# A change to a kernel

A Trainium2 kernel in raw Bass. Each change is traced through the code before it is run; then its result is given, and at the end why.

## The inputs

From the reference program:

~~~python
kernel_name = 'mk_seq_preln_d1_jaxref_r8_92be91'
_drawn_inputs = setup_inputs
def setup_inputs(seed: int=0):
    np.random.seed(seed)
    _w = jnp.asarray
    def _L0_attn_setup():
        import jax, jax.numpy as jnp
        import numpy as np
        B, L, D = (2, 256, 256)
        H, HK = (32, 8)
        HD = D // H
        W = 128
        key = jax.random.key(seed)
        ks = jax.random.split(key, 5)
        s = 1.0 / np.sqrt(D).astype(np.float32)
        return {'x': jax.random.normal(ks[0], (B, L, D), jnp.float32), 'wq': jax.random.normal(ks[1], (D, D), jnp.float32) * s, 'wk': jax.random.normal(ks[2], (D, HK * HD), jnp.float32) * s, 'wv': jax.random.normal(ks[3], (D, HK * HD), jnp.float32) * s, 'wo': jax.random.normal(ks[4], (D, D), jnp.float32) * s}
    _L0_attn_in = _L0_attn_setup()
    def _L0_ffn_setup():
        import jax, jax.numpy as jnp
        import numpy as np
        E, TOPK, H, I, NSH = (8, 2, 256, 640, 2)
        B, S = (2, 128)
        key = jax.random.key(seed)
        ks = jax.random.split(key, 8)
        sc = 0.02
        return {'x': jax.random.normal(ks[0], (B, S, H), dtype=jnp.float32), 'w_router': jax.random.normal(ks[1], (E, H), dtype=jnp.float32), 'wg': jax.random.normal(ks[2], (E, I, H), dtype=jnp.float32) * sc, 'wu': jax.random.normal(ks[3], (E, I, H), dtype=jnp.float32) * sc, 'wd': jax.random.normal(ks[4], (E, H, I), dtype=jnp.float32) * sc, 'sg': jax.random.normal(ks[5], (NSH, I, H), dtype=jnp.float32) * sc, 'su': jax.random.normal(ks[6], (NSH, I, H), dtype=jnp.float32) * sc, 'sd': jax.random.normal(ks[7], (NSH, H, I), dtype=jnp.float32) * sc}
    _L0_ffn_in = _L0_ffn_setup()
    _d = {'L0_attn_x': _L0_attn_in['x'], 'L0_attn_wq': _L0_attn_in['wq'], 'L0_attn_wk': _L0_attn_in['wk'], 'L0_attn_wv': _L0_attn_in['wv'], 'L0_attn_wo': _L0_attn_in['wo'], 'L0_ffn_w_router': _L0_ffn_in['w_router'], 'L0_ffn_wg': _L0_ffn_in['wg'], 'L0_ffn_wu': _L0_ffn_in['wu'], 'L0_ffn_wd': _L0_ffn_in['wd'], 'L0_ffn_sg': _L0_ffn_in['sg'], 'L0_ffn_su': _L0_ffn_in['su'], 'L0_ffn_sd': _L0_ffn_in['sd']}
    _x0 = _d['L0_attn_x']
    _d['L0_attn_x'] = jax.random.normal(jax.random.fold_in(jax.random.key(seed), 1), (2, 1024, 256), dtype=_x0.dtype)
    del _x0
    return _d
def setup_inputs(seed=0):
    import zlib
    import numpy as np
    out = dict(_drawn_inputs(seed))
    spreads = {}
    factors = {'L0_ffn_w_router': 3.41, 'L0_ffn_wg': 2.991, 'L0_ffn_wu': 2.963, 'L0_ffn_wd': 2.961}
    for name, (base, spread) in spreads.items():
        noise = np.random.default_rng([zlib.crc32(name.encode()), seed]).standard_normal(out[name].shape)
        drawn = base * np.exp(spread * noise) if base else spread * noise
        out[name] = jnp.asarray(drawn.astype(out[name].dtype))
    for name, factor in factors.items():
        out[name] = (out[name] * factor).astype(out[name].dtype)
    return out
~~~

## The kernel

This version passes the check below. Parts that the changes do not touch are left out, as marked.

~~~python
from contextlib import ExitStack
import numpy as np
import concourse.bass as bass
from concourse import mybir
P = 128
B, L, D = 2, 1024, 256
T = B * L
NT = T // P
H, KV, HD = 32, 8, 8
REP = H // KV
BAND = 128
E, TOPK, I, NSH = 8, 2, 640, 2
KD = D // P
KI = I // P
NC = 4
CT = T // NC
TPC = CT // P
NG = B * KV
# ... lines 19 to 27 left out
NTILE = TOPK * T // P + E
NSLOT = NTILE * P
ALU = mybir.AluOpType
ACT = mybir.ActivationFunctionType
AX = mybir.AxisListType.X
F32 = mybir.dt.float32
BF16 = mybir.dt.bfloat16
I32 = mybir.dt.int32
U32 = mybir.dt.uint32
ds = bass.ds
QC, KT = L // 512, L // P
UNITS = QC * KT
# ... lines 40 to 43 left out
FIRST = 1
# ... lines 45 to 51 left out
    qc, kt = divmod(u, KT)
# ... lines 53 to 62 left out
def build(nc, x, wq, wk, wv, wo, wr, wexp, wsh, out):
    q_scr = nc.dram_tensor("q_scr", [PARTS, NG, HD, REP * L], BF16).ap()
# ... lines 65 to 72 stand in the diff
            return ctx.enter_context(nc.sbuf_tensor(name, shape, dt))[tuple(slice(None) for _ in shape)]
# ... lines 74 to 80 stand in the diff
        rstd = sb("rstd", [P, TPC])
        wo_sb = sb("wo_sb", [P, KD, D])
        wr_sb = sb("wr_sb", [P, KD, E])
        logits = sb("logits", [P, NT, E])
# ... lines 85 to 96 stand in the diff
        onesb = sb("onesb", [P, P], BF16)
        WEXP = KD * 2 * I + KI * D
        arena = sb("arena", [P, E * WEXP])
        top = [0]
        def carve(n):
            a = arena[:, top[0]:top[0] + n]
            top[0] += n
            assert top[0] <= E * WEXP, top[0]
            return a
        wshare = sb("wshare", [P, NSH, WEXP])
        prob = carve(RING * 512).rearrange("p (c q) -> p c q", c=RING)
        ring_end = top[0]
        top[0] = 0
        xn1 = carve(2 * TPC * D).rearrange("p (s t d) -> p s t d", s=2, d=D)
        x1T = carve(2 * KD * CT).rearrange("p (s k t) -> p s k t", s=2, k=KD)
# ... lines 112 to 127 stand in the diff
        wv_sb = carve(KD * KV * HD).rearrange("p (k n) -> p k n", k=KD)
        vaug = carve(NG * KT * 32).rearrange("p (g t c) -> p g t c", g=NG, t=KT)
# ... lines 130 to 137 stand in the diff
        norms = carve(NC)
        norm = carve(1)
        norm_row = carve(6)
        flag = carve(1).bitcast(I32)
# ... lines 142 to 149 stand in the diff
            n = int(np.prod(shape))
            a = wshare[:, :, :].rearrange("p j n -> p (j n)")[:, top_w[0]:top_w[0] + n]
            top_w[0] += n
            assert top_w[0] <= NSH * WEXP
            return a
        xsb = carve_w(2, D).rearrange("p (s d) -> p s d", s=2)
        xsT = carve_w(2, KD, P).rearrange("p (s k t) -> p s k t", s=2, k=KD)
        gact = carve_w(2, I).rearrange("p (s i) -> p s i", s=2)
# ... lines 158 to 172 stand in the diff
        s_ready, s_free, masked, p_free, acc_free = (sem(n) for n in ("s_ready", "s_free", "masked", "p_free", "acc_free"))
        v_staged = sem("v_staged")
# ... lines 175 to 190 stand in the diff
        a_sq, a_norm, u_norm, u_top, u_root, u_row, u_bias, u_flag = (sem(n) for n in (
            "a_sq", "a_norm", "u_norm", "u_top", "u_root", "u_row", "u_bias", "u_flag"))
# ... lines 193 to 199 stand in the diff
        QK_STORE = 16 * 3
        STACK_IN = 16 * 2 * PARTS
        PAIR_IN = STACK_IN + 16
        block = ctx.enter_context(nc.Block())
        def wait_apart(eng, what, value):
            eng.wait_ge(what, value)
            eng.sem_inc(apart, 1)
        def layernorm(eng, src, dst, base, n0, xn_done, round_):
            n = n0
            for t in range(TPC):
                nc.vector.bn_stats(stats[:, t, :], src(t)).then_inc(dve_step, 1)
                n += 1
            for t in range(TPC):
                wait_apart(eng, dve_step, base + n0 + t + 1)
                nc.vector.bn_aggr(meanvar[:, t, :], stats[:, t, :]).then_inc(dve_step, 1)
                n += 1
            eng.wait_ge(dve_step, base + n)
            nc.vector.tensor_scalar(rstd[:, :], meanvar[:, :, 1], EPS, None, ALU.add).then_inc(ln_var, 1)
# ... lines 218 to 220 left out
            eng.wait_ge(dve_step, base + n)
# ... lines 222 to 227 left out
            last.then_inc(xn_done, 1)
            return n
# ... lines 230 to 236 stand in the diff
                             x[b * L:(b + 1) * L, :].rearrange("(t p) d -> p t d", p=P)).then_inc(x_half[b], 16)
            for dst, w in ((wq_sb, wq), (wk_sb, wk), (wv_sb, wv), (wo_sb, wo), (wr_sb, wr)):
                sp.dma_start(dst, w.rearrange("(k p) n -> p k n", p=P)).then_inc(w_in, 16)
            for j in range(NSH):
                sp.dma_start(wshare[:, j, :], wsh[j]).then_inc(wsh_in, 16)
            sp.wait_ge(zero_ready, 1)
            for n in range(2):
# ... lines 244 to 252 stand in the diff
                    for m in range(3):
                        sp.wait_ge(a_p2, (b * QC + qc) * 3 + m + 1)
                        rows = (q_rows[:, ds(b * (H * HD) + m * P, P), qc * CT:(qc + 1) * CT] if m < 2 else
                                k_scr[:, ds(b * (KV * HD), KV * HD), qc * CT:(qc + 1) * CT])
                        r = P if m < 2 else KV * HD
                        sp.dma_start(rows.rearrange("a r t -> r a t"), parts[0:r, qc, m, :, :]).then_inc(qk_stored[qc], 16)
            for qc in range(QC):
                sp.wait_ge(qk_stored[qc], B * QK_STORE + FIRST)
            sp.wait_ge(shift_stored, 32 + FIRST)
            sp.wait_ge(const, N_CONST)
            def load_stack(n, s, sems):
                for r in range(PARTS):
                    sp.dma_start(qst[r * 24:(r + 1) * 24, s, :, :],
                                 q_scr[:, ds(n, 1)].rearrange("a o d x -> (o a) d x")).then_inc(sems, 16)
# ... lines 267 to 270 left out
            with sp.If(sp.value_load(flag[0:1, 0:1], min_val=0, max_val=1) > 0):
# ... lines 272 to 278 left out
                sp.wait_ge(m_scores, NG * REP * KT + FIRST)
            def load_pair(n, s):
                load_stack(n, s, st_in[s])
                sp.dma_start(qst[ROWS:ROWS + SHIFT_ROWS, s, :, :],
                             shift_scr[ds(n, 1)].rearrange("o a (h t) q -> (o a) h (t q)", h=REP)).then_inc(st_in[s], 16)
            def store_acc(n, qc):
                sp.wait_ge(acc_free, n * QC + (2 + qc + 1))
                for h in range(REP):
                    sp.dma_start(o_scr[qc, ds(n, 1), h, :, :].rearrange("o r t -> (o r) t"),
                                 osb[32 * h:32 * h + 2 * HD, qc, :]).then_inc(o_stored[qc], 16)
# ... lines 289 to 295 left out
                    store_acc(n, 1)
            load_pair(0, 0)
# ... lines 298 to 344 stand in the diff
            def step(ins):
                n[0] += 1
# ... lines 347 to 349 left out
            nc.gpsimd.affine_select(out=ident[:, :], in_=ident[:, :], compare_op=ALU.not_equal, fill=1.0, base=0,
                                    pattern=[[-1, P]], channel_multiplier=1).then_inc(first_const, 1)
            nc.gpsimd.memset(zero[:, :], 0.0).then_inc(zero_ready, 1)
            step(nc.gpsimd.memset(headsum[:, :, :], 1.0))
            for w, rows in enumerate((REP * HD, HD)):
                step(nc.gpsimd.affine_select(out=headsum[:, w, :], in_=headsum[:, w, :], compare_op=ALU.is_ge, fill=0.0,
                                             base=0, pattern=[[-rows, 32]], channel_multiplier=1))
                nc.gpsimd.affine_select(out=headsum[:, w, :], in_=headsum[:, w, :], compare_op=ALU.is_ge, fill=0.0,
                                        base=rows - 1, pattern=[[rows, 32]], channel_multiplier=-1) \
                    .then_inc(first_const, 1)
            step(nc.gpsimd.memset(vaug[:, :, :, :], 0.0))
            nc.gpsimd.memset(vaug[:, :, :, HD:2 * HD], 1.0).then_inc(first_const, 1)
            nc.gpsimd.memset(qst[:, :, :, :].bitcast(F32), 0.0).then_inc(const, 1)
            nc.gpsimd.memset(kst[:, :, :], 1.0).then_inc(const, 1)
            nc.gpsimd.memset(ones_row[:, :], 1.0).then_inc(const, 1)
            step(nc.gpsimd.memset(before[:, :], 1.0))
            nc.gpsimd.affine_select(out=before[:, :], in_=before[:, :], compare_op=ALU.is_gt, fill=0.0, base=0,
                                    pattern=[[1, P]], channel_multiplier=-1).then_inc(const, 1)
# ... lines 368 to 374 stand in the diff
            wide = (2 * KT - 1) * P
            step(nc.gpsimd.memset(bandmask[:, :], MASKED))
            step(nc.gpsimd.affine_select(out=bandmask[:, :], in_=bandmask[:, :], compare_op=ALU.is_gt, fill=0.0,
                                         base=(KT - 1) * P, pattern=[[-1, wide]], channel_multiplier=1))
            nc.gpsimd.affine_select(out=bandmask[:, :], in_=bandmask[:, :], compare_op=ALU.is_ge, fill=0.0,
                                    base=BAND - (KT - 1) * P, pattern=[[1, wide]], channel_multiplier=-1) \
                .then_inc(band_ready, 1)
            with pool.Fori(0, NG) as n_:
                for u in range(UNITS):
                    for qt, own in masked_tiles(u):
                        wait_apart(pool, s_free, n_ * NGR + (2 + last_group(u) + 1))
                        c0 = u * REP % RING
                        ap = prob[:, c0:c0 + REP, qt * P:(qt + 1) * P]
                        last = nc.gpsimd.affine_select(
# ... lines 389 to 415 stand in the diff
            def root(n):
                act.wait_ge(ln_var, n)
# ... lines 418 to 437 left out
            act.sem_inc(p_free, UNITS)
            with act.Fori(0, NG) as n:
                for k, (c, m) in enumerate(GROUPS):
                    back, u = freed_by(k)
                    act.wait_ge(p_free, n * UNITS + (UNITS * (1 - back) + u + 1))
# ... lines 443 to 445 left out
                        bias=shift_by[:, 0:1], scale=SCALE).then_inc(s_free, 1)
            def x2_out(c):
# ... lines 448 to 459 stand in the diff
                        x2_out(c + 1)
            root(NC + 1)
            x2_out(0)
            with act.Fori(0, NC - 1) as c:
# ... lines 464 to 469 stand in the diff
                nc.scalar.copy(xsT[:, p, :, :], ps[:, 7, 0:D].rearrange("p (k t) -> p k t", k=KD)).then_inc(e_xT, 1)
            def gate(j, p):
# ... lines 472 to 482 left out
            gate(NTILE - 1, 1)
        @block.vector
        def _(dve):
# ... lines 486 to 491 stand in the diff
            dve.wait_ge(first_const, N_FIRST)
            with dve.Fori(0, B) as b:
                for qc in range(QC):
# ... lines 495 to 497 left out
                for qc in range(QC):
                    c = b * QC + qc
                    dve.wait_ge(a_v, c + 1)
                    nc.vector.tensor_copy(vaug[:, ds(b * KV, KV), qc * TPC:(qc + 1) * TPC, 0:HD],
                                          ps[:, 5, 0:TPC * KV * HD].rearrange("p (t g d) -> p g t d", t=TPC, g=KV)) \
                        .then_inc(a_vsb, 1)
                    for m in range(3):
                        r = P if m < 2 else KV * HD
                        dve.wait_ge(a_p0, c * 3 + m + 1)
                        nc.vector.tensor_tensor(rem[0:r, qc, m, :], ps[0:r, 2 + m, :], parts[0:r, qc, m, 0, :],
                                                ALU.subtract).then_inc(a_rem, 1)
# ... lines 509 to 534 left out
            base = NC * A_DVE
# ... lines 536 to 557 left out
            def pair_out(g, s, more):
                for qc in range(QC):
                    dve.wait_ge(p_free, g * UNITS + (UNITS + (qc + 1) * KT))
                    dve.wait_ge(o_stored[qc], g * (16 * REP) + FIRST)
                    nc.vector.tensor_copy(osb[:, qc, :], ps[:, 6 + qc, :]).then_inc(acc_free, 1)
                if more:
                    stage_values(g + 2, s)
            stage_values(0, 0)
            stage_values(1, 1)
# ... lines 567 to 574 stand in the diff
            def normalize(c):
                dve.wait_ge(c_in, c * 64 + 64)
                nc.vector.reciprocal(denom, denom).then_inc(dve_step, 1)
                dve.wait_ge(dve_step, c * C_DVE + (first_base + 1))
                nc.vector.tensor_tensor(numer, numer, denom, ALU.mult).then_inc(c_oT, 1)
            def new_rows(c):
                n = 1
                for t in range(TPC):
                    dve.wait_ge(c_proj, c * 2 + (t // 2 + 1 + FIRST))
                    nc.vector.tensor_tensor(x_rows(c, t), x_rows(c, t), ps[:, 6 + t // 2, t % 2 * D:(t % 2 + 1) * D],
# ... lines 585 to 591 stand in the diff
            def xT_copy(c):
                dve.wait_ge(c_tp, c + 1)
                dve.wait_ge(c_xT, c * KD + KD)
                nc.vector.tensor_copy(xTc, ps[:, 6:8, :]).then_inc(c_xTc, 1)
            def logits_out(c):
                dve.wait_ge(c_lg, c + 1)
                nc.vector.tensor_scalar(logits[:, ds(c * TPC, TPC), :],
# ... lines 599 to 613 stand in the diff
                        xT_copy(c + 1)
                    if more and q == 6:
# ... lines 616 to 631 stand in the diff
                count[0] += 1
                ins.then_inc(dve_step, 1)
# ... lines 634 to 640 stand in the diff
                link(nc.vector.tensor_scalar(score, rt[:, 0], 1.0, None, ALU.add))
                link(nc.vector.reciprocal(score, score))
                def best(s, m, one):
# ... lines 644 to 652 left out
                nc.vector.tensor_copy(selb[:, :, :], sel).then_inc(r_sel, 1)
# ... lines 654 to 657 left out
            def place():
                dve.wait_ge(r_rank, 1)
# ... lines 660 to 663 left out
                for sh in (1, 2, 4, 8):
                    link(nc.vector.tensor_copy(scan[1 - a][:, 0:sh], scan[a][:, 0:sh]))
                    link(nc.vector.tensor_tensor(scan[1 - a][:, sh:NT], scan[a][:, sh:NT], scan[a][:, 0:NT - sh], ALU.add))
                    a = 1 - a
                link(nc.vector.tensor_tensor(pre, scan[a], total, ALU.subtract))
# ... lines 669 to 675 stand in the diff
                a = 0
                for sh in (1, 2, 4):
                    link(nc.vector.tensor_copy(ends[1 - a][:, 0:sh], ends[a][:, 0:sh]))
                    link(nc.vector.tensor_tensor(ends[1 - a][:, sh:E], ends[a][:, sh:E], ends[a][:, 0:E - sh], ALU.add))
                    a = 1 - a
                link(nc.vector.tensor_tensor(start, ends[a], ntile, ALU.subtract))
# ... lines 682 to 698 stand in the diff
                                        ps[:, 0:3, :].rearrange("p b n -> p (b n)")[:, I:2 * I], ALU.mult) \
                    .then_inc(e_hid, 1)
            def hT_out(j, p):
# ... lines 702 to 729 stand in the diff
            pe.wait_ge(w_in, 16 * 5)
            with pe.Fori(0, B) as b:
                for qc in range(QC):
# ... lines 733 to 739 left out
                    pe.wait_ge(a_xT, c * KD + KD)
# ... lines 741 to 826 left out
            def project(c):
                pe.wait_ge(c_oT, c + 1)
                pe.wait_ge(c_lsb, c + FIRST)
                for t in range(TPC):
# ... lines 831 to 834 left out
                    if t % 2:
                        last.then_inc(c_proj, 1)
            def transpose_rows(c):
                pe.wait_ge(c_xn, c + 1)
# ... lines 839 to 850 left out
            def ranks():
                pe.wait_ge(r_sel, 1)
# ... lines 853 to 858 stand in the diff
                for half in range(2):
                    for k in range(KD):
                        o = k * 2 * I + half * I + (q % KI) * P
# ... lines 862 to 875 stand in the diff
            def shared(c, more):
                for q in range(STEPS):
                    shared_up(c, q)
                    if more and q == 1:
                        project(c + 1)
# ... lines 881 to 893 stand in the diff
            pe.wait_ge(wsh_in, 16 * NSH)
            with pe.Fori(0, NC - 1) as c:
                shared(c, True)
# ... lines 897 to 904 stand in the diff
                pe.wait_ge(e_in[p], half * 16 + 16)
# ... lines 906 to 908 left out
                last.then_inc(e_tx, 1)
            PIECES = [(n0, min(512, 2 * I - n0)) for n0 in range(0, 2 * I, 512)]
            def routed_up(j, p, e, pieces, done):
                if not done:
                    pe.wait_ge(e_xT, j + 1 + FIRST)
                    pe.wait_ge(e_hid, j + FIRST)
# ... lines 915 to 957 left out
_OUT = ((B, L, D), "float32")
def kernel(**inputs):
# ... lines 960 to 976 left out
    }
# ... lines 978 to 984 stand in the diff
~~~

## The check

Each version is built for the chip and then run in the instruction-level simulator with its race detector on. The run must end, and the outputs must be finite and agree with the reference within bounds. A version can fail by a data race, a semaphore race, a deadlock, NaN or inf, wrong values, a read of memory that it has not written, or a refusal by the build. The simulator fills memory that was never written with NaN and refuses most reads of bytes that still belong to an earlier tile.

## Change 1, to the kernel above

~~~diff
--- before.py
+++ after.py
@@ -65,8 +65,7 @@
     k_scr = nc.dram_tensor("k_scr", [PARTS, NG * HD, L], BF16).ap()
     shift_scr = nc.dram_tensor("shift_scr", [NG, SHIFT_ROWS, REP * KT, P], BF16).ap()
     o_scr = nc.dram_tensor("o_scr", [QC, NG, REP, 2 * HD, CT], F32).ap()
-    slots_in = nc.dram_tensor("slots_in", [NSLOT, D], F32).ap()
-    slots_out = nc.dram_tensor("slots_out", [NSLOT, D], F32).ap()
+    xn_scr = nc.dram_tensor("xn_scr", [T + P, D], F32).ap()
     ctx = ExitStack()
     with ctx:
         def sb(name, shape, dt=F32):
@@ -74,7 +73,7 @@
         def sem(name):
             return ctx.enter_context(nc.semaphore(name))
         xres = sb("xres", [P, NT, D])
-        xn2 = sb("xn2", [P, NT, D])
+        x2T = sb("x2T", [P, KD, T])
         ident = sb("ident", [P, P])
         stats = sb("stats", [P, TPC, 6])
         meanvar = sb("meanvar", [P, TPC, 2])
@@ -85,12 +84,21 @@
         rt = sb("rt", [P, 10, NT, E])
         per_t = sb("per_t", [P, 8, NT])
         per_e = sb("per_e", [P, 6, E])
-        slot_ix = sb("slot_ix", [P, TOPK, NT], I32)
+        from_tile = sb("from_tile", [P, NT, NTILE + 1])
+        token_less_T = sb("token_less_T", [P, NT])
+        slot_w = sb("slot_w", [P, NTILE])
+        slot_from = sb("slot_from", [P, NTILE], I32)
+        slot_to = sb("slot_to", [P, NTILE], I32)
+        slot_f = sb("slot_f", [P, NTILE])
+        row_no = sb("row_no", [P, NTILE])
+        column = sb("column", [P, P])
+        now_from = sb("now_from", [P, 2], I32)
+        now_to = sb("now_to", [P, 2], I32)
         cmp = sb("cmp", [P, NTILE, E])
         tile_ef = sb("tile_ef", [P, NTILE])
         tile_e = sb("tile_e", [P, NTILE], I32)
         steps = sb("steps", [P, NTILE])
-        steps128 = sb("steps128", [P, NT])
+        tile_starts = sb("tile_starts", [P, NTILE + 1])
         prio = sb("prio", [P, NT, E])
         selb = sb("selb", [P, NT, E], BF16)
         before = sb("before", [P, P], BF16)
@@ -112,16 +120,19 @@
         rem = carve(2 * 3 * CT).rearrange("p (s m t) -> p s m t", s=2, m=3)
         parts = carve(2 * 3 * PARTS * CT // 2).bitcast(BF16).rearrange("p (s m a t) -> p s m a t", s=2, m=3, a=PARTS)
         assert top[0] <= ring_end
-        FAR = 4
-        HR = 5
+        FAR = 6
+        HR = 3
         top[0] = FAR * WEXP
         numer = carve(KD * CT).rearrange("p (k t) -> p k t", k=KD)
         denom = carve(KD * CT).rearrange("p (k t) -> p k t", k=KD)
         xnc = carve(TPC * D).rearrange("p (t d) -> p t d", d=D)
         xTc = carve(KD * CT).rearrange("p (k t) -> p k t", k=KD)
-        x2T = carve(KD * T).rearrange("p (k t) -> p k t", k=KD)
         hsh = carve(HR * CT).rearrange("p (s t) -> p s t", s=HR)
         gsh = carve(2 * CT).rearrange("p (s t) -> p s t", s=2)
+        last_hsh = x2T[:, 0, 0:HR * CT].rearrange("p (s t) -> p s t", s=HR)
+        last_gsh = xres[:, 0:TPC, :].rearrange("p t d -> p (t d)").rearrange("p (s t) -> p s t", s=2)
+        pos_hot = xres[:, TPC:3 * TPC, :].rearrange("p t d -> p (t d)").rearrange("p (t q) -> p t q", t=NT)
+        tile_hot = x2T[:, 1, 0:2 * NT * NTILE].rearrange("p (t v j) -> p t v j", t=NT, v=2)
         top[0] = ring_end
         wq_sb = carve(KD * D).rearrange("p (k n) -> p k n", k=KD)
         wk_sb = carve(KD * KV * HD).rearrange("p (k n) -> p k n", k=KD)
@@ -130,8 +141,11 @@
         vst = carve(2 * KT * 32).rearrange("p (s t c) -> p s t c", s=2, t=KT)
         qst = carve(2 * REP * L // 2).bitcast(BF16).rearrange("p (s h q) -> p s h q", s=2, h=REP)
         kst = carve(2 * L // 2).bitcast(BF16).rearrange("p (s k) -> p s k", s=2)
+        assert top[0] <= FAR * WEXP
+        top[0] = FAR * WEXP
         bandmask = carve((2 * KT - 1) * P)
         maxjunk = carve(2 * L).rearrange("p (s k) -> p s k", s=2)
+        assert top[0] >= FAR * WEXP + 2 * KD * CT
         rowmax = carve(REP * KT)
         headsum = carve(2 * 32 // 2).bitcast(BF16).rearrange("p (w c) -> p w c", w=2)
         squares = carve(2 * 3 * CT // 2).bitcast(BF16).rearrange("p (s m t) -> p s m t", s=2, m=3)
@@ -142,8 +156,9 @@
         shift_by = carve(1)
         ones_row = carve(P)
         shift = carve(SHIFT_ROWS * P // 2).bitcast(BF16).rearrange("p (a q) -> p a q", a=SHIFT_ROWS)
+        zero = carve(D)
+        top[0] = E * WEXP - QC * 512
         osb = carve(QC * 512).rearrange("p (s q) -> p s q", s=QC)
-        zero = carve(4 * D)
         wall = arena[:, :].rearrange("p (e n) -> p e n", e=E)
         top_w = [0]
         def carve_w(*shape):
@@ -158,15 +173,13 @@
         hid = carve_w(2, I).rearrange("p (s i) -> p s i", s=2)
         hidT = carve_w(2, KI, P).rearrange("p (s k t) -> p s k t", s=2, k=KI)
         ysb = carve_w(2, D).rearrange("p (s d) -> p s d", s=2)
-        GS = 4
-        ygat = carve_w(GS, TOPK, D).rearrange("p (s k d) -> p s k d", s=GS, k=TOPK)
         ps = ctx.enter_context(nc.psum_tensor("ps", [P, 8, 512], F32))[:, :, :]
         w_in, const = sem("w_in"), sem("const")
         dve_step, pool_step = sem("dve_step"), sem("pool_step")
         a_xn, a_tp, a_xT, a_proj, a_v, a_vsb = (sem(n) for n in ("a_xn", "a_tp", "a_xT", "a_proj", "a_v", "a_vsb"))
         a_p0, a_rem, a_p1, a_p2 = (sem(n) for n in ("a_p0", "a_rem", "a_p1", "a_p2"))
         qk_stored = [sem("qk_stored0"), sem("qk_stored1")]
-        zeroed, shift_stored = sem("zeroed"), sem("shift_stored")
+        shift_stored = sem("shift_stored")
         m_in, m_scores, m_free, m_t, m_shift = (sem(n) for n in ("m_in", "m_scores", "m_free", "m_t", "m_shift"))
         m_step = sem("m_step")
         st_in = [sem("st_in0"), sem("st_in1")]
@@ -175,16 +188,15 @@
         o_stored = [sem("o_stored0"), sem("o_stored1")]
         c_in, c_oT, c_proj, c_xn, c_kept, c_tp = (sem(n) for n in ("c_in", "c_oT", "c_proj", "c_xn", "c_kept", "c_tp"))
         c_xT, c_xTc, c_lg, c_lsb = (sem(n) for n in ("c_xT", "c_xTc", "c_lg", "c_lsb"))
-        r_exp, r_sel, r_rank, r_slots, r_tiles, scattered = (sem(n) for n in (
-            "r_exp", "r_sel", "r_rank", "r_slots", "r_tiles", "scattered"))
+        r_exp, r_sel, r_rank, r_hot, r_table, r_tiles, r_index = (sem(n) for n in (
+            "r_exp", "r_sel", "r_rank", "r_hot", "r_table", "r_tiles", "r_index"))
         wsh_in, wexp_lo, wexp_hi = sem("wsh_in"), sem("wexp_lo"), sem("wexp_hi")
         s_gu, s_act, s_hid, s_down, s_out = (sem(n) for n in ("s_gu", "s_act", "s_hid", "s_down", "s_out"))
         e_in = [sem("e_in0"), sem("e_in1")]
         e_tx, e_xT, e_gu, e_act, e_hid, e_th, e_hT, e_mm, e_y = (sem(n) for n in (
             "e_tx", "e_xT", "e_gu", "e_act", "e_hid", "e_th", "e_hT", "e_mm", "e_y"))
-        e_stored = [sem("e_stored0"), sem("e_stored1")]
-        y_in = [sem(f"y_in{s}") for s in range(GS)]
-        y_used, out_stored = sem("y_used"), sem("out_stored")
+        row_out = [sem(f"row_out{c}") for c in range(NC)]
+        e_added, y_free, now_ix, padded = sem("e_added"), sem("y_free"), sem("now_ix"), sem("padded")
         apart = sem("apart")
         ln_var, ln_sd = sem("ln_var"), sem("ln_sd")
         first_const, zero_ready, x_half = sem("first_const"), sem("zero_ready"), [sem("x_half0"), sem("x_half1")]
@@ -193,7 +205,7 @@
         u_shift, u_step, a_normax = sem("u_shift"), sem("u_step"), sem("a_normax")
         band_ready = sem("band_ready")
         N_FIRST = 5
-        N_CONST = 8
+        N_CONST = 11
         A_LN = 2 * TPC + 1 + TPC - 1
         A_DVE = A_LN
         C_DVE = 1 + TPC + 2 * TPC + 1 + TPC - 1
@@ -230,7 +242,7 @@
         @block.sync
         def _(sp):
             for one in (*qk_stored, m_scores, shift_stored, *o_stored, c_proj, c_kept, m_shift, s_hid, s_out, e_xT,
-                        e_hid, e_hT, e_y, *e_stored, a_vsb, a_normax, c_lsb):
+                        e_hid, e_hT, e_y, a_vsb, a_normax, c_lsb):
                 sp.sem_inc(one, FIRST)
             for b in range(B):
                 sp.dma_start(xres[:, b * KT:(b + 1) * KT, :],
@@ -244,9 +256,8 @@
                 sp.dma_start(shift_scr[n * 8:(n + 1) * 8].rearrange("n a r q -> (n a r) q")
                              .rearrange("(p x) q -> p (x q)", p=P),
                              zero.bitcast(BF16)[:, 0:512]).then_inc(shift_stored, 16)
-            for n in range(NTILE // 4):
-                sp.dma_start(slots_in[4 * P * n:4 * P * (n + 1), :].rearrange("(t p) d -> p t d", p=P),
-                             zero.rearrange("p (t d) -> p t d", d=D)).then_inc(zeroed, 16)
+            for rows in (xn_scr, out):
+                sp.dma_start(rows[T:T + P, :], zero).then_inc(padded, 16)
             q_rows = q_scr.rearrange("a n d (h l) -> a (n d h) l", l=L)
             with sp.Fori(0, B) as b:
                 for qc in range(QC):
@@ -298,47 +309,38 @@
             load_pair(1, 1)
             with sp.Fori(0, NG // 2 - 1) as it:
                 pair_io(it, False)
+            def load_sums(c):
+                b, qc = divmod(c, QC)
+                for k in range(KD):
+                    for part, dst in ((0, numer), (1, denom)):
+                        n0 = b * KV + k * (KV // 2)
+                        sp.dma_start(dst[:, k, :], o_scr[qc, n0:n0 + KV // 2, :, part * HD:(part + 1) * HD, :]
+                                     .rearrange("n h d t -> (n h) d t")).then_inc(c_in, 16)
+            sp.wait_ge(o_stored[0], 16 * REP * KV + FIRST)
+            load_sums(0)
             pair_io(NG // 2 - 1, True)
+            for c in range(1, NC):
+                b, qc = divmod(c, QC)
+                sp.wait_ge(o_stored[qc], 16 * REP * KV * (b + 1) + FIRST)
+                sp.wait_ge(c_proj, c * 2 + FIRST)
+                load_sums(c)
+            sp.wait_ge(p_free, (NG + 1) * UNITS)
             for qc in range(QC):
                 sp.wait_ge(o_stored[qc], 16 * REP * NG + FIRST)
-            sp.wait_ge(p_free, (NG + 1) * UNITS)
-            with sp.Fori(0, B) as b:
-                for qc in range(QC):
-                    c = b * QC + qc
-                    sp.wait_ge(c_proj, c * 2 + FIRST)
-                    for k in range(KD):
-                        for part, dst in ((0, numer), (1, denom)):
-                            sp.dma_start(dst[:, k, :], o_scr[qc, ds(b * KV + k * (KV // 2), KV // 2), :,
-                                                             part * HD:(part + 1) * HD, :]
-                                         .rearrange("n h d t -> (n h) d t")).then_inc(c_in, 16)
             for e in range(FAR):
                 sp.dma_start(wall[:, e, :], wexp[e]).then_inc(wexp_lo, 16)
-            sp.wait_ge(s_down, NC)
-            sp.wait_ge(c_kept, NC + FIRST)
+            def store_rows(c):
+                sp.wait_ge(s_out, c * TPC + TPC + FIRST)
+                sp.dma_start(out[c * CT:(c + 1) * CT, :].rearrange("(t p) d -> p t d", p=P),
+                             xres[:, c * TPC:(c + 1) * TPC, :]).then_inc(row_out[c], 16)
+            for c in range(NC - 1):
+                store_rows(c)
+            sp.wait_ge(c_lsb, NC + FIRST)
+            sp.wait_ge(c_kept, 16 * NC + FIRST)
             for e in range(FAR, E):
                 sp.dma_start(wall[:, e, :], wexp[e]).then_inc(wexp_hi, 16)
-            sp.wait_ge(scattered, 16 * TOPK * NT)
-            def load_tile(j, p):
-                sp.dma_start(xsb[:, p, :], slots_in[ds(j * P, P), :]).then_inc(e_in[p], 16)
-            def store_tile(j, p):
-                sp.wait_ge(e_y, j + 1 + FIRST)
-                sp.dma_start(slots_out[ds(j * P, P), :], ysb[:, p, :]).then_inc(e_stored[p], 16)
-            load_tile(0, 0)
-            load_tile(1, 1)
-            with sp.Fori(0, NTILE // 2 - 1) as i:
-                for p in range(2):
-                    j = i * 2 + p
-                    sp.wait_ge(e_tx, j + 1)
-                    load_tile(j + 2, p)
-                    store_tile(j, p)
-            store_tile(NTILE - 2, 0)
-            store_tile(NTILE - 1, 1)
-            for p in range(2):
-                sp.wait_ge(e_stored[p], 16 * NTILE // 2 + FIRST)
-            for t in range(NT):
-                sp.wait_ge(y_used, t + 1)
-                sp.dma_start(out[t * P:(t + 1) * P, :], xres[:, t, :]).then_inc(out_stored, 16)
-            sp.wait_ge(out_stored, 16 * NT)
+            store_rows(NC - 1)
+            sp.wait_ge(e_added, 16 * NTILE)
         @block.gpsimd
         def _(pool):
             n = [0]
@@ -368,7 +370,13 @@
             nc.gpsimd.memset(onesb[:, :], 1.0).then_inc(const, 1)
             nc.gpsimd.iota(steps[:, :], [[1, NTILE]], base=0, channel_multiplier=0,
                            allow_small_or_imprecise_dtypes=True).then_inc(const, 1)
-            nc.gpsimd.iota(steps128[:, :], [[P, NT]], base=0, channel_multiplier=0,
+            nc.gpsimd.iota(row_no[:, :], [[0, NTILE]], base=0, channel_multiplier=1,
+                           allow_small_or_imprecise_dtypes=True).then_inc(const, 1)
+            nc.gpsimd.iota(column[:, :], [[1, P]], base=0, channel_multiplier=0,
+                           allow_small_or_imprecise_dtypes=True).then_inc(const, 1)
+            nc.gpsimd.iota(token_less_T[:, :], [[P, NT]], base=-T, channel_multiplier=1,
+                           allow_small_or_imprecise_dtypes=True).then_inc(const, 1)
+            nc.gpsimd.iota(tile_starts[:, :], [[P, NTILE + 1]], base=0, channel_multiplier=0,
                            allow_small_or_imprecise_dtypes=True).then_inc(const, 1)
             nc.gpsimd.iota(prio[:, :, :], [[0, NT], [-1, E]], base=E, channel_multiplier=0,
                            allow_small_or_imprecise_dtypes=True).then_inc(const, 1)
@@ -389,27 +397,38 @@
                             out=ap, in_=ap, compare_op=ALU.is_ge if own else ALU.is_gt, fill=0.0, base=0,
                             pattern=[[0, REP], [-1 if own else 1, P]], channel_multiplier=1 if own else -1)
                         last.then_inc(masked, 1)
-            with pool.Fori(0, NC) as c:
-                pool.wait_ge(c_xn, c + 1)
-                nc.gpsimd.tensor_copy(xn2[:, ds(c * TPC, TPC), :], xnc).then_inc(c_kept, 1)
-            pool.wait_ge(c_kept, NC + FIRST)
-            pool.wait_ge(zeroed, 16 * NTILE // 4)
-            pool.wait_ge(r_slots, TOPK)
-            for k in range(TOPK):
-                for t in range(NT):
-                    nc.gpsimd.indirect_dma_start(
-                        out=slots_in, out_offset=bass.IndirectOffsetOnAxis(ap=slot_ix[:, k, t:t + 1].bitcast(U32), axis=0),
-                        in_=xn2[:, t, :], in_offset=None).then_inc(scattered, 16)
-            for p in range(2):
-                pool.wait_ge(e_stored[p], 16 * NTILE // 2 + FIRST)
-            for t in range(NT):
-                if t >= GS:
-                    pool.wait_ge(y_used, t - GS + 1)
-                for k in range(TOPK):
-                    nc.gpsimd.indirect_dma_start(
-                        out=ygat[:, t % GS, k, :], out_offset=None, in_=slots_out,
-                        in_offset=bass.IndirectOffsetOnAxis(ap=slot_ix[:, k, t:t + 1].bitcast(U32), axis=0)) \
-                        .then_inc(y_in[t % GS], 16)
+            def stage(dst, src, n):
+                nc.gpsimd.tensor_copy(dst, src).then_inc(now_ix, 1)
+                wait_apart(pool, now_ix, n)
+            def gather(j, p, n):
+                stage(now_from[:, p:p + 1], slot_from[:, ds(j, 1)], n)
+                nc.gpsimd.indirect_dma_start(
+                    out=xsb[:, p, :], out_offset=None, in_=xn_scr,
+                    in_offset=bass.IndirectOffsetOnAxis(ap=now_from[:, p:p + 1].bitcast(U32), axis=0)).then_inc(e_in[p], 16)
+            def add(j, p, n):
+                pool.wait_ge(e_y, j + 1 + FIRST)
+                stage(now_to[:, p:p + 1], slot_to[:, ds(j, 1)], n)
+                nc.gpsimd.indirect_dma_start(
+                    out=out, in_=ysb[:, p, :], in_offset=None, compute_op=ALU.add,
+                    out_offset=bass.IndirectOffsetOnAxis(ap=now_to[:, p:p + 1].bitcast(U32), axis=0)).then_inc(e_added, 16)
+                pool.wait_ge(e_added, j * 16 + 16)
+                pool.sem_inc(y_free, 1)
+            pool.wait_ge(c_kept, 16 * NC + FIRST)
+            pool.wait_ge(padded, 32)
+            pool.wait_ge(r_index, 2)
+            pool.wait_ge(s_down, NC)
+            gather(0, 0, 1)
+            gather(1, 1, 2)
+            for c in range(NC):
+                pool.wait_ge(row_out[c], 16)
+            with pool.Fori(0, NTILE // 2 - 1) as i:
+                for p in range(2):
+                    j = i * 2 + p
+                    pool.wait_ge(e_tx, j + 1)
+                    gather(j + 2, p, i * 4 + (p * 2 + 3))
+                    add(j, p, i * 4 + (p * 2 + 4))
+            add(NTILE - 2, 0, NTILE * 2 - 1)
+            add(NTILE - 1, 1, NTILE * 2)
         @block.scalar
         def _(act):
             act.sem_inc(s_free, 2)
@@ -448,12 +467,14 @@
                 act.wait_ge(c_tp, c + 1)
                 for k in range(KD):
                     nc.scalar.copy(x2T[:, k, ds(c * CT, CT)], ps[:, 6 + k, :]).then_inc(c_xT, 1)
+                act.dma_start(xn_scr[ds(c * CT, CT), :].rearrange("(t p) d -> p t d", p=P), xnc).then_inc(c_kept, 16)
             STEPS = NSH * KI
             def shared(c, more):
                 for q in range(STEPS):
                     act.wait_ge(s_gu, c * STEPS + (q + 1))
                     act.wait_ge(s_hid, c * STEPS + max(q - 1, 0) + FIRST)
-                    nc.scalar.activation(gsh[:, q % 2, :], ps[:, 2 * (q % 2), :], ACT.Silu).then_inc(s_act, 1)
+                    nc.scalar.activation((gsh if more else last_gsh)[:, q % 2, :], ps[:, 2 * (q % 2), :],
+                                         ACT.Silu).then_inc(s_act, 1)
                     if more and q == 1:
                         root(c + (NC + 2))
                     if more and q == 4:
@@ -464,6 +485,7 @@
                 shared(c, True)
             act.wait_ge(c_lsb, NC + FIRST)
             nc.scalar.activation(rt[:, 0, :, :], logits[:, :, :], ACT.Exp, scale=-1.0).then_inc(r_exp, 1)
+            act.wait_ge(row_out[0], 16)
             shared(NC - 1, False)
             def xT_out(j, p):
                 act.wait_ge(e_tx, j + 1)
@@ -486,6 +508,7 @@
             dve.sem_inc(m_free, 2)
             dve.sem_inc(a_p1, 3)
             dve.sem_inc(acc_free, 2)
+            dve.sem_inc(y_free, 2)
             nc.vector.memset(squares[KV * HD:P, :, 2, :], 0.0).then_inc(first_const, 1)
             dve.wait_ge(x_half[0], 16)
             dve.wait_ge(x_half[1], 16)
@@ -567,8 +590,6 @@
             with dve.Fori(0, NG // 2 - 1) as it:
                 for s in range(2):
                     pair_out(it * 2 + s, s, True)
-            for s in range(2):
-                pair_out(NG - 2 + s, s, False)
             def x_rows(c, t):
                 return xres[:, ds(c * TPC + t, 1), :].rearrange("p o d -> p (o d)")
             first_base = base
@@ -585,7 +606,7 @@
                                             ALU.add).then_inc(dve_step, 1)
                     n += 1
                 dve.wait_ge(dve_step, c * C_DVE + (first_base + n))
-                wait_apart(dve, c_kept, c + FIRST)
+                wait_apart(dve, c_kept, c * 16 + FIRST)
                 n = layernorm(dve, lambda t: x_rows(c, t), lambda t: xnc[:, t, :], c * C_DVE + first_base, n, c_xn,
                               c + (NC + 1))
                 assert n == C_DVE, (n, C_DVE)
@@ -599,15 +620,15 @@
                                         ps[:, 6, 0:TPC * E].rearrange("p (t e) -> p t e", t=TPC), LEAST, None,
                                         ALU.max).then_inc(c_lsb, 1)
             STEPS = NSH * KI
-            def shared(c, more, select, place):
+            def shared(c, more, select=None, place=None, slot_rows=None, slot_table=None):
                 if more:
                     normalize(c + 1)
                 else:
                     select()
                 for q in range(STEPS):
                     dve.wait_ge(s_act, c * STEPS + (q + 1))
-                    nc.vector.tensor_tensor(hsh[:, q % HR, :], gsh[:, q % 2, :], ps[:, 2 * (q % 2) + 1, :], ALU.mult) \
-                        .then_inc(s_hid, 1)
+                    nc.vector.tensor_tensor((hsh if more else last_hsh)[:, q % HR, :], (gsh if more else last_gsh)[:, q % 2, :],
+                                            ps[:, 2 * (q % 2) + 1, :], ALU.mult).then_inc(s_hid, 1)
                     if more and q == 1:
                         new_rows(c + 1)
                     if more and q == 4:
@@ -616,16 +637,22 @@
                         logits_out(c + 1)
                     if not more and q == 1:
                         place()
+                    if not more and q in (2, 3):
+                        slot_rows(q - 2)
+                    if not more and q == 5:
+                        slot_table()
                 dve.wait_ge(s_down, c + 1)
                 for t in range(TPC):
                     nc.vector.tensor_tensor(x_rows(c, t), x_rows(c, t), ps[:, 4 + t // 2, t % 2 * D:(t % 2 + 1) * D],
                                             ALU.add).then_inc(s_out, 1)
             normalize(0)
+            for s in range(2):
+                pair_out(NG - 2 + s, s, False)
             new_rows(0)
             xT_copy(0)
             logits_out(0)
             with dve.Fori(0, NC - 1) as c:
-                shared(c, True, None, None)
+                shared(c, True)
             base += NC * C_DVE
             count = [base]
             def link(ins):
@@ -634,7 +661,7 @@
                 dve.wait_ge(dve_step, count[0])
             score, eq, first, second, s2, sel, pre = (rt[:, i] for i in range(1, 8))
             scan = [rt[:, 8], rt[:, 9]]
-            m1, m2, top, wsum, w1, w2, slotf = (per_t[:, i] for i in range(7))
+            m1, m2, top, wsum, w1, w2, slot0, slot1 = (per_t[:, i] for i in range(8))
             over = lambda v: v.unsqueeze(2).to_broadcast([P, NT, E])
             def select():
                 dve.wait_ge(r_exp, 1)
@@ -669,7 +696,7 @@
                 ntile, end0, end1, start = (per_e[:, i] for i in range(4))
                 link(nc.vector.tensor_tensor(cmp[:, 0:NT, :].rearrange("p k e -> p e k"),
                                              scan[a][:, NT - 1].unsqueeze(2).to_broadcast([P, E, NT]),
-                                             steps128[:, :].unsqueeze(1).to_broadcast([P, E, NT]), ALU.is_gt))
+                                             tile_starts[:, 0:NT].unsqueeze(1).to_broadcast([P, E, NT]), ALU.is_gt))
                 link(nc.vector.reduce_sum(ntile, cmp[:, 0:NT, :].rearrange("p k e -> p e k"), AX))
                 link(nc.vector.tensor_copy(end0, ntile))
                 ends = [end0, end1]
@@ -682,17 +709,43 @@
                 link(nc.vector.tensor_scalar(start, start, float(P), None, ALU.mult))
                 link(nc.vector.tensor_tensor(pre, pre, start.unsqueeze(1).to_broadcast([P, NT, E]), ALU.add))
                 link(nc.vector.tensor_tensor(pre, pre, rank, ALU.add))
-                for k, one in enumerate((first, second)):
+                for slot, one in ((slot0, first), (slot1, second)):
                     link(nc.vector.tensor_tensor(eq, pre, one, ALU.mult))
-                    link(nc.vector.reduce_sum(slotf, eq, AX))
-                    nc.vector.tensor_copy(slot_ix[:, k, :], slotf).then_inc(r_slots, 1)
-                    dve.wait_ge(r_slots, k + 1)
+                    link(nc.vector.reduce_sum(slot, eq, AX))
                 link(nc.vector.tensor_tensor(cmp[:, :, :], ends[a].unsqueeze(1).to_broadcast([P, NTILE, E]),
                                              steps[:, :].unsqueeze(2).to_broadcast([P, NTILE, E]), ALU.is_le))
                 link(nc.vector.reduce_sum(tile_ef[:, :], cmp[:, :, :], AX))
                 link(nc.vector.tensor_scalar(tile_ef[:, :], tile_ef[:, :], float(E - 1), None, ALU.min))
                 nc.vector.tensor_copy(tile_e[:, :], tile_ef[:, :]).then_inc(r_tiles, 1)
-            shared(NC - 1, False, select, place)
+            def slot_rows(k):
+                slot, w, tiles = (slot0, slot1)[k], (w1, w2)[k], wsum
+                over_tiles = lambda v, n: v.unsqueeze(2).to_broadcast([P, NT, n])
+                if k:
+                    dve.wait_ge(r_table, 1)
+                else:
+                    dve.wait_ge(row_out[1], 16)
+                    dve.wait_ge(row_out[2], 16)
+                link(nc.vector.tensor_tensor(from_tile[:, :, :], over_tiles(slot, NTILE + 1),
+                                             tile_starts[:, :].unsqueeze(1).to_broadcast([P, NT, NTILE + 1]), ALU.is_ge))
+                link(nc.vector.reduce_sum(tiles, from_tile[:, :, 1:], AX))
+                link(nc.vector.scalar_tensor_tensor(out=slot, in0=tiles, scalar=-float(P), in1=slot, op0=ALU.mult, op1=ALU.add))
+                link(nc.vector.tensor_tensor(tile_hot[:, :, 1, :], from_tile[:, :, 0:NTILE], from_tile[:, :, 1:],
+                                             ALU.subtract))
+                nc.vector.tensor_tensor(pos_hot, column[:, :].unsqueeze(1).to_broadcast([P, NT, P]),
+                                        slot.unsqueeze(2).to_broadcast([P, NT, P]), ALU.is_equal).then_inc(r_hot, 1)
+                link(nc.vector.tensor_tensor(tile_hot[:, :, 0, :], tile_hot[:, :, 1, :], over_tiles(token_less_T[:, :], NTILE),
+                                             ALU.mult))
+                nc.vector.tensor_tensor(tile_hot[:, :, 1, :], tile_hot[:, :, 1, :], over_tiles(w, NTILE), ALU.mult) \
+                    .then_inc(r_hot, 1)
+            def slot_table():
+                dve.wait_ge(r_table, TOPK)
+                link(nc.vector.tensor_copy(slot_w[:, :], ps[:, 6, NTILE:2 * NTILE]))
+                link(nc.vector.tensor_scalar(slot_f[:, :], ps[:, 6, 0:NTILE], 0.0, None, ALU.is_equal))
+                link(nc.vector.tensor_tensor(slot_f[:, :], slot_f[:, :], row_no[:, :], ALU.mult))
+                link(nc.vector.tensor_tensor(slot_f[:, :], slot_f[:, :], ps[:, 6, 0:NTILE], ALU.add))
+                nc.vector.tensor_scalar(slot_to[:, :], slot_f[:, :], float(T), None, ALU.add).then_inc(r_index, 1)
+                nc.vector.tensor_scalar(slot_from[:, :], ps[:, 6, 0:NTILE], float(T), None, ALU.add).then_inc(r_index, 1)
+            shared(NC - 1, False, select, place, slot_rows, slot_table)
             def up(j, p):
                 dve.wait_ge(e_act, j + 1)
                 nc.vector.tensor_tensor(hid[:, p, :], gact[:, p, :],
@@ -702,28 +755,22 @@
                 dve.wait_ge(e_th, j + 1)
                 nc.vector.tensor_copy(hidT[:, p, :, :].rearrange("p k t -> p (k t)"),
                                       ps[:, 4:6, :].rearrange("p b n -> p (b n)")[:, 0:I]).then_inc(e_hT, 1)
-            def y_out(j, p, half):
+            def y_out(j, p):
                 dve.wait_ge(e_mm, j + 1)
-                dve.wait_ge(e_stored[p], half * 16 + FIRST)
-                nc.vector.tensor_copy(ysb[:, p, :], ps[:, 6, 0:D]).then_inc(e_y, 1)
+                wait_apart(dve, y_free, j + 1)
+                nc.vector.tensor_scalar(ysb[:, p, :], ps[:, 6, 0:D], slot_w[:, ds(j, 1)], None, ALU.mult).then_inc(e_y, 1)
             up(0, 0)
             with dve.Fori(0, NTILE // 2 - 1) as i:
                 for p in range(2):
                     j = i * 2 + p
                     hT_out(j, p)
                     up(j + 1, 1 - p)
-                    y_out(j, p, i)
+                    y_out(j, p)
             hT_out(NTILE - 2, 0)
             up(NTILE - 1, 1)
-            y_out(NTILE - 2, 0, NTILE // 2 - 1)
+            y_out(NTILE - 2, 0)
             hT_out(NTILE - 1, 1)
-            y_out(NTILE - 1, 1, NTILE // 2 - 1)
-            for t in range(NT):
-                dve.wait_ge(y_in[t % GS], 16 * TOPK * (t // GS + 1))
-                link(nc.vector.scalar_tensor_tensor(out=xres[:, t, :], in0=ygat[:, t % GS, 0, :], scalar=w1[:, t:t + 1],
-                                                    in1=xres[:, t, :], op0=ALU.mult, op1=ALU.add))
-                nc.vector.scalar_tensor_tensor(out=xres[:, t, :], in0=ygat[:, t % GS, 1, :], scalar=w2[:, t:t + 1],
-                                               in1=xres[:, t, :], op0=ALU.mult, op1=ALU.add).then_inc(y_used, 1)
+            y_out(NTILE - 1, 1)
         @block.tensor
         def _(pe):
             pe.wait_ge(first_const, N_FIRST)
@@ -853,6 +900,12 @@
                 sel = selb[:, :, :].rearrange("p t e -> p (t e)")
                 nc.tensor.matmul(ps[:, 6, 0:NT * E], before[:, :], sel, start=True, stop=True)
                 nc.tensor.matmul(ps[:, 7, 0:NT * E], onesb[:, :], sel, start=True, stop=True).then_inc(r_rank, 1)
+            def slot_products(k):
+                for t in range(NT):
+                    last = nc.tensor.matmul(ps[:, 6, 0:2 * NTILE], pos_hot[:, t, :],
+                                            tile_hot[:, t, :, :].rearrange("p v j -> p (v j)"),
+                                            start=(k == 0 and t == 0), stop=(k == TOPK - 1 and t == NT - 1))
+                last.then_inc(r_table, 1)
             STEPS = NSH * KI
             def shared_up(c, q):
                 pe.wait_ge(s_hid, c * STEPS + max(q - 1, 0) + FIRST)
@@ -862,14 +915,14 @@
                         last = nc.tensor.matmul(ps[:, 2 * (q % 2) + half, :], wshare[:, q // KI, o:o + P],
                                                 x2T[:, k, ds(c * CT, CT)], start=(k == 0), stop=(k == KD - 1))
                 last.then_inc(s_gu, 1)
-            def shared_down(c, q):
+            def shared_down(c, q, more):
                 if q == 0:
                     pe.wait_ge(s_out, c * TPC + FIRST)
                 pe.wait_ge(s_hid, c * STEPS + (q + 1) + FIRST)
                 o = KD * 2 * I + (q % KI) * D
                 for t in range(TPC):
                     last = nc.tensor.matmul(ps[:, 4 + t // 2, t % 2 * D:(t % 2 + 1) * D],
-                                            hsh[:, q % HR, t * P:(t + 1) * P], wshare[:, q // KI, o:o + D],
+                                            (hsh if more else last_hsh)[:, q % HR, t * P:(t + 1) * P], wshare[:, q // KI, o:o + D],
                                             start=(q == 0 and t % 2 == 0), stop=(q == STEPS - 1), skip_group_check=True)
                 if q == STEPS - 1:
                     last.then_inc(s_down, 1)
@@ -881,13 +934,16 @@
                     if not more and q == 1:
                         ranks()
                     if q >= 2:
-                        shared_down(c, q - 2)
+                        shared_down(c, q - 2, more)
+                    if not more and q in (3, 4):
+                        pe.wait_ge(r_hot, (q - 2) * 2)
+                        slot_products(q - 3)
                     if more and q == 4:
                         transpose_rows(c + 1)
                     if more and q == 6:
                         router(c + 1)
-                shared_down(c, STEPS - 2)
-                shared_down(c, STEPS - 1)
+                shared_down(c, STEPS - 2, more)
+                shared_down(c, STEPS - 1, more)
             project(0)
             transpose_rows(0)
             router(0)
@@ -897,8 +953,8 @@
             shared(NC - 1, False)
             pe.wait_ge(s_out, NC * TPC + FIRST)
             pe.wait_ge(r_tiles, 1)
-            pe.wait_ge(wexp_lo, 16 * 4)
-            pe.wait_ge(wexp_hi, 16 * 4)
+            pe.wait_ge(wexp_lo, 16 * FAR)
+            pe.wait_ge(wexp_hi, 16 * (E - FAR))
             def expert(j):
                 return pe.value_load(tile_e[0:1, ds(j, 1)], min_val=0, max_val=E - 1)
             def routed_xT(j, p, half):
@@ -978,7 +1034,7 @@
     arrays = {k: np.ascontiguousarray(v) for k, v in arrays.items()}
     nc = bacc.Bacc("TRN2", target_bir_lowering=False, num_devices=1)
     args = [nc.dram_tensor(k, v.shape, mybir.dt.from_np(v.dtype), kind="ExternalInput").ap() for k, v in arrays.items()]
-    args.append(nc.dram_tensor("out", (T, D), F32, kind="ExternalOutput").ap())
+    args.append(nc.dram_tensor("out", (T + P, D), F32, kind="ExternalOutput").ap())
     build(nc, *args)
     r = run_bass_kernel_spmd(nc, [arrays], core_ids=[0])
-    return r.results[0]["out"].reshape(_OUT[0])
+    return r.results[0]["out"][:T].reshape(_OUT[0])
~~~

### Trace

1. The diff, in order.
- DRAM: `slots_in`, `slots_out` go; `xn_scr` [2176, 256] arrives.
- SBUF: `xn2` becomes `x2T`, and slot tables are added.
- Arena: FAR 4 to 6, HR 5 to 3, `zero` 4*D to D, `osb` moved to the end; `last_hsh`, `tile_hot` alias `x2T`; `last_gsh`, `pos_hot` alias `xres`.
- `ygat` goes; semaphores renamed; N_CONST 8 to 11.
- SP: pad stores, `load_sums(0)` before the last `pair_io`, `store_rows`.
- Pool: iotas, `gather`/`add` replace scatter and gather.
- ACT: `xnc` DMA on `c_kept`, wait on `row_out[0]`.
- DVE: `y_free` seed; `normalize(0)` now precedes the last two `pair_out`; `slot_rows`, `slot_table`; `y_out` scales.
- PE: `slot_products` in bank 6; `wexp` waits use FAR.
- Host: `out` gets T+P rows.

2. Constants. `const` receives qst, kst, ones_row, before, onesb, steps, row_no, column, token_less_T, tile_starts, prio: 11. That agrees with N_CONST.

3. Arena places. WEXP = 3840, FAR*WEXP = 23040. The far tail is numer 23040, denom 24064, xnc 25088, xTc 26112, hsh 27136 to 28672, gsh to 29696, exactly where `osb` starts (30720 - 1024). The early tenants are bandmask 23040 to 24960, maxjunk to 27008, and squares to 28608, with `shift_by` near 28620. `load_sums(0)` touches only numer and denom, over bandmask and 128 columns of maxjunk. Can those still be live? They serve the row maximum, which precedes `load_pair(0, 0)`; the printed attention loop masks `prob` on Pool. `shift_by` lies in hsh, written only after attention ends. RING is left out, so the new `assert top[0] <= FAR * WEXP` cannot be summed.

4. `zero` lies inside gsh. Can ACT write gsh while the pad DMAs still read it? SP issues the pads ahead of the q/k stores and waits for those in full on the same queue. The Trainium skill's DMA page says that when a later descriptor of one engine's queue completes, an earlier one has finished reading, and 128-row copies use all 16 engines. Closed for the reads.

5. HR = 3. `hsh[q % 3]` at q replaces q-3. DVE waits `s_act` for q, hence `s_gu` for q, and PE issues `shared_down(q-3)` before `shared_up(q)`. The TensorE page states that matmuls complete in program order. Slot reuse holds, chunk boundary included (9 then 0).

6. Aliases in the last chunk. `last_hsh` covers x2T columns 0 to 1535 and `tile_hot` 1280 columns; chunk 3 reads 1536 to 2047. `last_gsh` covers xres tiles 0 to 3, behind `act.wait_ge(row_out[0], 16)`. `pos_hot` covers tiles 4 to 11, behind `row_out[1]` and `[2]`. No live reader remains.

7. Slot tables. `r_hot` gains 2 per k; PE at q=3 waits 2, at q=4 waits 4. DVE's second `slot_rows` waits `r_table` 1, set at PE q=3; `slot_table` waits 2, set at q=4. No cycle. Products are one-hot, so slot values are token-T, and empty slots give 0: destination T+row, source the zero row T. Within a tile there is one expert, so destinations are unique.

8. Pool loop. Stages: 1, 2, then i*4+3 to i*4+6, i=18 ending at 78, then 79 and 80: 80 copies in all. `add` waits `e_added` j*16+16 before the next. `y_free` starts at 2, so j=2 needs add(0). `now_from[:, p]` is reused after `e_tx` j+1, which follows the gather's landing. SP's last wait, 640, is 16*40.

9. `o_stored[0]` at 513. Could a later store fill the count? DVE copies `osb` for g only after `o_stored[qc]` reaches g*64+1, so stores of different g do not overlap. Closed. SP reaches this wait after `pair_io(6)`, which needs nothing from DVE beyond pair 13, and DVE then waits on `c_in` 64: no deadlock.

10. What did the old order around `normalize(0)` provide? Formerly DVE ran `pair_out(14)`, `pair_out(15)`, then `normalize(0)`, whose last op does `.then_inc(c_oT, 1)`. PE's `project(0)` begins `pe.wait_ge(c_oT, c + 1)`, so `c_oT` = 1 also proved that DVE had copied the accumulators: `nc.vector.tensor_copy(osb[:, qc, :], ps[:, 6 + qc, :])`, banks 6 and 7.

11. The new order. DVE finishes pair 13, runs `normalize(0)` as soon as chunk 0's sums land, and only then `pair_out(14)` and `(15)`. Since `pair_out` for 15 waits `p_free` up to 15*16+16+16 = 272, PE's last accumulation comes after `c_oT` can already be 1.

12. Where does `project(0)` write? `new_rows` reads its result as `ps[:, 6 + t // 2, ...]`: t=0,1 in bank 6, t=2,3 in bank 7, the accumulators' own banks. Does its second wait help? `pe.wait_ge(c_lsb, c + FIRST)` is 1 for c=0, and SP seeds `c_lsb` with 1 at the start; it passes at once. So after pair 15's last matmul PE may go straight into writing banks 6 and 7, while DVE, released by that same matmul, reads bank 7.

13. Could another line order them? The printed waits before `project(0)` carry none on `acc_free` for pair 15, and the diff adds none. SP's later `load_sums(1)` comes after `c_proj`, too late. PE's attention tail (lines 741 to 826) is left out; a final `acc_free` wait there would have been redundant before. The PSUM page makes a TensorE write and a VectorE read of one bank and quadrant at once an error, and the overwritten accumulator would also be lost.

14. Weighing. Spaces, slot arithmetic, and semaphore counts close. The remaining fault is met at the end of attention on every input: PE's `project(0)` writes banks 6 and 7 unordered with DVE's `pair_out(15)` copies, because `c_oT` no longer implies them. The race detector should report this; only an unseen wait would save it.

Verdict before the run: it fails with a data race (chance of passing: 12 in 100).

### Result

The version passed the check.

## Why change 1 passed

A near version failed with a data race:

~~~text
RaceCondition: Single-core race (core 0)
WRITE(arena) without proper synchronization with prior op READ(arena) that updates o_stored0 to 977, but this WRITE only waited on o_stored0 >= 961. The prior op is SDMA packets on HWDGE queue of SP (qSPDynamicHW) engines 0,1,2,3,4,5,6,7,8,9,10,11,12,13,14,15 (#261 on engine 0).
Prior Instruction I-426 :  SP DMACopy wait:S[acc_free]>=33 out=[dt.float32@o_scr_set+491520:[[512, 16], [1, 512]]] in=[dt.float32@arena_set+28877:[[30720, 16], [1, 512]]] queue=qSPDynamicHW mode=Copy oob_is_err=True cce_op=AluOpType.bypass single_packet=False ant_dge_precooked=True  update:S[o_stored0]+=16
[cut]
~~~

From that version to this one:

~~~diff
--- before.py
+++ after.py
@@ -157,6 +157,7 @@
         ones_row = carve(P)
         shift = carve(SHIFT_ROWS * P // 2).bitcast(BF16).rearrange("p (a q) -> p a q", a=SHIFT_ROWS)
+        zero = carve(D)
+        top[0] = E * WEXP - QC * 512
         osb = carve(QC * 512).rearrange("p (s q) -> p s q", s=QC)
-        zero = carve(D)
         wall = arena[:, :].rearrange("p (e n) -> p e n", e=E)
         top_w = [0]
~~~

The early `load_sums(0)` lets chunk work start while the last pairs' accumulators are still being stored from `osb`. DVE's copy for pair 15 waits only for `o_stored` 961 (15*64+1), and SP's `o_stored` wait for 1025 no longer stands before `normalize(0)`. So nothing that the chunk phase writes without passing that wait may share bytes with `osb`.

`top[0] = E * WEXP - QC * 512` ensures that: `osb` is 29696 to 30720, and `gsh`, after `hsh` with HR = 3, ends at 29696. The next writer there is the load of the last expert, which SP issues only after its wait for 1025.

In the near version `osb` followed `shift` and began at 28877, the column in the message, so it ran to 29901 across `gsh` (28672 to 29696). The message's read is pair 15's first `osb` store (`acc_free` 33 = 15*2+3), taking `o_stored0` to 977. A write that knew only 961 met it; likely this is ACT's Silu into `gsh`, the chunk-phase buffer on those columns. `zero`, now inside `gsh`, is read long before. The rule is the code's layout and waits, confirmed by the message. What orders `project(0)` on banks 6 and 7 is not printed; the pass shows only that the checker found no conflict there.

On a chip. No chip run of this version is shown, and a pass in the simulator leaves that open.

The trace in hindsight. Steps 12 to 14 went wrong. Step 13 said "a final `acc_free` wait there would have been redundant before" and treated the omitted attention tail of PE as holding no wait. That was assumed: the printed lines show only that `c_oT` no longer proves the copies, not that nothing else does. `dve.sem_inc(acc_free, 2)`, with SP adding 2 in its own count, points to a consumer that tracks free accumulator banks, probably PE. So the finding was an open question, not a race.

Step 3 did note that `gsh` ends "exactly where `osb` starts", but asked only whether `numer`, `denom` and `hsh` meet live tenants. It did not ask whether `osb` outlives the start of `gsh`, which is the overlap that the added `top[0]` line avoids. Steps 5 to 9 recount correctly (80 index copies, 640 on `e_added`, 513), as does the 272 of step 11.

To carry over. When work is moved ahead of a wait that once separated two phases, list the buffers of the earlier phase still being read and compare their columns with every buffer the later phase writes. A missing order that could stand in omitted lines is an open question, not a finding.
